# A change to a kernel

A Trainium2 kernel in raw Bass. Each change is traced through the code before it is run; then its result is given, and at the end why.

## The inputs

From the reference program:

~~~python
kernel_name = 'mk_gnn_preln_d4_gnn_r32_7d69ca'
~~~

The reference program's inputs, by name, type and shape:

~~~text
x: float32 [3125, 128]
src: int32 [100000]
dst: int32 [100000]
edge_attr_16: float32 [100000, 16]
L0_gnn_biclique_mask: float32 [128]
L0_gnn_W: float32 [128, 128]
L0_gnn_attn: float32 [128]
L1_gnn_W: float32 [128, 384]
L1_gnn_W_edge: float32 [16, 384]
L1_gnn_att_src: float32 [3, 128]
L1_gnn_att_dst: float32 [3, 128]
L1_gnn_att_edge: float32 [3, 128]
L1_gnn_gat_bias: float32 [384]
L1_gnn_lin_W: float32 [384, 128]
L1_gnn_lin_b: float32 [128]
L1_gnn_ln_g: float32 [128]
L1_gnn_ln_b: float32 [128]
L2_gnn_W: float32 [8, 128, 128]
L2_gnn_b: float32 [8, 128]
L2_gnn_W_dict: float32 [128, 8]
L2_gnn_b_dict: float32 [8]
L3_gnn_W_proj: float32 [128, 128]
L3_gnn_W_skip: float32 [128, 128]
L3_gnn_a_src: float32 [1, 8, 16]
L3_gnn_a_tgt: float32 [1, 8, 16]
~~~

## The kernel

This version passes the check below. Parts that the changes do not touch are left out, as marked.

~~~python
from contextlib import ExitStack
import concourse.bass as bass
from concourse import mybir
F32 = mybir.dt.float32
I32 = mybir.dt.int32
ALU = mybir.AluOpType
ACT = mybir.ActivationFunctionType
AX = mybir.AxisListType
P = 128
N = 3125
E = 100000
D = 128
# ... lines 13 to 20 left out
KW = 8
EA = 16
H1 = 3
H3 = 8
C3 = D // H3
K2 = 8
GROUP = 2
BODY = 32
HAND = 4
DEPTH = 2
# ... lines 31 to 35 left out
CH = STEPS // NCH
ACCW = H1 * D + 2 * H1
RW = D + KW
BIG = 1.0e37
LN_EPS = 1e-5
assert CH <= P and STEPS == NCH * CH and BODY % (HAND * DEPTH) == 0
def build_gnn(nc, x, src, dst, edge_attr, L0_mask, L0_W, L0_attn, L1_W, L1_We, L1_as, L1_ad, L1_ae,
              L1_gb, L1_lW, L1_lb, L1_g, L1_b, L2_W, L2_b, L2_Wd, L2_bd, L3_Wp, L3_Ws, L3_as, L3_at, out):
    ctx = ExitStack()
    with ctx:
        def sb(name, shape, dt=F32):
            return ctx.enter_context(nc.sbuf_tensor(name, shape, dt))
# ... lines 48 to 60 left out
        tables = [dram(f"table{L}", (NP, w)) for L, w in enumerate((D + 1, D + H1, D, D + H3))]
# ... lines 62 to 64 left out
        edge_rows = dram("edge_rows", (EP // P, P * KW))
        seeds = dram("seeds", (EP + NP, KW))
        seeds_edges = seeds[0:EP, :]
        xs = sb("xs", [P, NB, D])
        hs = sb("hs", [P, NB, D])
        A1 = sb("A1", [P, 2 * NP + NB * RW])
        A2 = sb("A2", [P, EC * KW])
        A3 = sb("A3", [P, STEPS * KW])
        a_edge = sb("a_edge", [P, EC, H1])
        gath = sb("gath", [P, BODY, RW])
        onehot = sb("onehot", [P, HAND * DEPTH, P])
        weighted = sb("weighted", [P, HAND * DEPTH, ACCW])
        idx_step = sb("idx_step", [P, STEPS + 2 * BODY], I32)
        idx_ring = sb("idx_ring", [P, 2, BODY], I32)
        dst_step = sb("dst_step", [P, STEPS + HAND])
        keep_f = sb("keep_f", [P, EC])
        scan_tmp = sb("scan_tmp", [P, EC])
        iota_row = sb("iota_row", [P, P])
        iota_p = sb("iota_p", [P, 1])
        iota_hi = sb("iota_hi", [P, NB])
        ident = sb("ident", [P, P])
        tri = sb("tri", [P, P])
        ones = sb("ones", [P, P])
        carry_row = sb("carry_row", [KW, 6, P + 1])
        carry_col = sb("carry_col", [P, 4, KW])
        blk_reg = sb("blk_reg", [1, GROUPS], I32)
        deg = sb("deg", [P, NB])
        seed_idx = sb("seed_idx", [P, NB], I32)
        small = sb("small", [P, 16, NB])
        scal = sb("scal", [P, 2 * KW, NB])
        row_pens = sb("row_pens", [H1, 2, STEPS])
        borders = sb("borders", [BODY, 2, 4, P])
# ... lines 97 to 103 stand in the diff
        row_b = sb("row_b", [H1, BODY + 1])
        row_col = sb("row_col", [BODY, 2, KW])
        edge_cols = sb("edge_cols", [P, 2, KW])
        last_max = sb("last_max", [P, KW])
        rescale = sb("rescale", [P, 3, KW])
        first_hot = sb("first_hot", [P, 1])
        pick_first = sb("pick_first", [P, P])
        pick_last = sb("pick_last", [P, P])
        wbuf = sb("wbuf", [P, 3 * 384])
        wnat = sb("wnat", [P, 384])
        bias_row = sb("bias_row", [P, D])
        ps = ctx.enter_context(nc.psum_tensor("ps", [P, 8, 512], F32))
        seed_vals = A2[:, 0:NB * KW].rearrange("p (b k) -> p b k", k=KW)
        SE = A2[:, :].rearrange("p (c k) -> p c k", k=KW)
        DB = A3[:, 0:EC * KW].rearrange("p (c k) -> p c k", k=KW)
        WS = A3[:, :].rearrange("p (s k) -> p s k", k=KW)
        tmp = A1[:, 0:NP].rearrange("p (b f) -> p b f", f=D)
        hT = A1[:, NP:2 * NP].rearrange("p (b f) -> p b f", f=D)
        tab = A1[:, 2 * NP:2 * NP + NB * RW].rearrange("p (b w) -> p b w", w=RW)
        hW = tab[:, :, 0:D]
        dve_chain = ctx.enter_context(nc.semaphore("dve_chain"))
        dve_count = [0]
        def link(dve, ins):
            dve_count[0] += 1
            ins.then_inc(dve_chain, 1)
            dve.wait_ge(dve_chain, dve_count[0])
        loaded = sem("loaded")
        pads_set = sem("pads_set")
        iota_set = sem("iota_set")
        pad_i = A2[0:1, 0:3 * PAD + 4].bitcast(I32)
        with nc.Block() as block:
            @block.sync
            def _(sp):
                sp.dma_start(src_flat.rearrange("a b -> (a b)")[0:E].unsqueeze(0), src.unsqueeze(0)).then_inc(loaded, 16)
                sp.dma_start(dst_flat.rearrange("a b -> (a b)")[0:E].unsqueeze(0), dst.unsqueeze(0)).then_inc(loaded, 16)
                sp.dma_start(dst_ext[1:E + 1].unsqueeze(0), dst.unsqueeze(0)).then_inc(loaded, 16)
# ... lines 140 to 142 left out
                sp.dma_start(src_flat.rearrange("a b -> (a b)")[E:EP].unsqueeze(0), pad_i[:, 0:PAD]).then_inc(loaded, 16)
                sp.dma_start(dst_flat.rearrange("a b -> (a b)")[E:EP].unsqueeze(0), pad_i[:, PAD:2 * PAD]).then_inc(loaded, 16)
                sp.dma_start(dst_ext[E + 1:EP + 2].unsqueeze(0), pad_i[:, PAD:2 * PAD + 1]).then_inc(loaded, 16)
                sp.dma_start(dst_ext[0:1].unsqueeze(0), pad_i[:, 2 * PAD + 2:2 * PAD + 3]).then_inc(loaded, 16)
                sp.dma_start(seeds.rearrange("(p a) k -> p (a k)", p=P), A3[:, 0:(EP + NP) * KW // P]).then_inc(loaded, 16)
                sp.wait_ge(loaded, 10 * 16)
            @block.vector
            def _(dve):
# ... lines 151 to 157 left out
                dve.memset(dst_step[:, STEPS:STEPS + HAND], -1.0)
# ... lines 159 to 161 left out
                dve.tensor_scalar(pick_first[:], iota_p[:, 0:1].broadcast_to([P, P]), 0.0, None, ALU.is_equal)
                dve.tensor_scalar(pick_last[:], iota_p[:, 0:1].broadcast_to([P, P]), float(P - 1), None, ALU.is_equal)
# ... lines 164 to 175 left out
        before = A2[0:NB, 2 * EC:3 * EC]
# ... lines 177 to 190 left out
        with nc.Block() as block:
            @block.sync
            def _(sp):
                sp.dma_start(prev_i, dst_ext[0:EP].rearrange("(p c) -> p c", p=P)).then_inc(plan_in, 16)
                sp.dma_start(cur_i, dst_ext[1:EP + 1].rearrange("(p c) -> p c", p=P)).then_inc(plan_in, 16)
                with nc.allow_non_contiguous_dma("one element per tile"):
                    sp.dma_start(last_i.unsqueeze(2), dst_flat[:, P - 1:P].unsqueeze(0)).then_inc(plan_in, 16)
# ... lines 198 to 221 left out
            def _(dve):
# ... lines 223 to 247 left out
                dve.tensor_copy(by_step, in_or_after.unsqueeze(2).broadcast_to([NB, GROUPS, GROUP])).then_inc(plan_ready, 1)
# ... lines 249 to 256 left out
                dve.tensor_copy(carry_col[:, 0, :], scan_tmp[:, 0:1].broadcast_to([P, KW]))
# ... lines 258 to 292 left out
        with nc.Block() as block:
            @block.gpsimd
            def _(pool):
                for c in range(NCH):
                    pool.indirect_dma_start(src_rows[0:CH, c * P:(c + 1) * P], None, src_flat,
                                            bass.IndirectOffsetOnAxis(ap=tile_i[0:CH, c:c + 1], axis=0)).then_inc(step_rows_in, 16)
                    pool.indirect_dma_start(dst_rows[0:CH, c * P:(c + 1) * P], None, dst_flat,
                                            bass.IndirectOffsetOnAxis(ap=tile_i[0:CH, c:c + 1], axis=0)).then_inc(step_rows_in, 16)
            @block.sync
            def _(sp):
                sp.dma_start(wnat[0:EA, :], L1_We).then_inc(w_in, 16)
                sp.dma_start(wbuf[0:EA, 0:384], L1_ae.rearrange("h c -> (h c)").unsqueeze(0).broadcast_to([EA, 384])).then_inc(w_in, 16)
# ... lines 305 to 311 left out
                for q in range(NQ):
# ... lines 313 to 316 left out
                    if here:
                        sp.dma_start(ea_in[FULL:FULL + 1, 0:here * P],
                                     ea_view[FULL * PER + q * EQ:FULL * PER + q * EQ + here, :].rearrange("t w -> (t w)").unsqueeze(0)).then_inc(ea_loaded, 16)
# ... lines 320 to 323 left out
                sp.dma_start(dst_by_step[0:1].unsqueeze(0), step_ends[:, 0:1]).then_inc(whole_out, 16)
                sp.dma_start(dst_by_step[1 + STEPS * P:2 + STEPS * P].unsqueeze(0), step_ends[:, 1:2]).then_inc(whole_out, 16)
# ... lines 326 to 329 left out
            def _(pe):
                pe.transpose(ps[0:KW, 0, 0:P], carry_col[:, 0, :], ident[:]).then_inc(carry_turned, 1)
# ... lines 332 to 352 left out
            def _(act):
                for q in range(NQ):
# ... lines 355 to 357 left out
                    act.copy(ea_T[:, 0:12 * P].rearrange("p (b c) -> p b c", c=512), ps[:, 3:6, :])
                    act.copy(ea_T[:, 12 * P:EQ * P], ps[:, 6, 0:2 * P]).then_inc(ea_kept, 1)
                    act.wait_ge(ae_done, q + 1)
                    act.copy(a_edge[:, q * EQ * 8:(q + 1) * EQ * 8, :].rearrange("p c h -> p (c h)"), ps[:, 7, 0:EQ * 24]).then_inc(ae_kept, 1)
            @block.vector
            def _(dve):
# ... lines 364 to 377 left out
                dve.tensor_copy(carry_row[:, 0, 0:P], ps[0:KW, 0, 0:P])
# ... lines 379 to 386 left out
        with nc.Block() as block:
            @block.sync
            def _(sp):
# ... lines 390 to 394 left out
                with nc.allow_non_contiguous_dma("one element per step"):
                    for way, e in ((0, P - 1), (1, 0)):
                        sp.dma_start(row_pens_out[way].rearrange("(c s) -> s c", c=NCH).unsqueeze(2),
                                     border_rows[0:CH, :, 2 + way, e:e + 1]).then_inc(borders_out, 16)
                sp.wait_ge(borders_out, 48)
                for k in range(H1):
                    sp.dma_start(pens_raw[k:k + 1, :, :], row_pens_out.unsqueeze(0)).then_inc(pens_in, 16)
                sp.wait_ge(pens_in, 16 * H1)
            @block.vector
            def _(dve):
# ... lines 405 to 409 left out
                for c in range(NCH):
                    f, b = border_rows[0:CH, c, 0, :], border_rows[0:CH, c, 1, :][:, ::-1]
                    dve.tensor_tensor_scan(border_rows[0:CH, c, 2, :], f, f, 0.0, ALU.min, ALU.min)
                    last = dve.tensor_tensor_scan(border_rows[0:CH, c, 3, :][:, ::-1], b, b, 0.0, ALU.min, ALU.min)
                last.then_inc(border_set, 1)
# ... lines 415 to 418 left out
        def per_node(v):
            return v.unsqueeze(2).broadcast_to([P, NB, D])
        def per_feature(v):
            return v.unsqueeze(1).broadcast_to([P, NB, D])
# ... lines 423 to 447 left out
        def keep_blocks(act, target, turned, kept, scale=None):
            for g in range(-(-NB // 4)):
# ... lines 450 to 452 left out
                act.activation(target[:, 4 * g:4 * g + n, :], got, ACT.Copy if scale is None else ACT.Identity,
                               scale=1.0 if scale is None else scale).then_inc(kept, 1)
        def scans(L, jobs):
# ... lines 456 to 459 left out
            def run(dve, k, job, out, initial):
                K, source, draft, target, factor, frow, op0, op1, neutral, rev = job
                way = slice(None, None, -1) if rev else slice(None)
                return dve.tensor_tensor_scan(out[:, way], factor[:][:, way], source(k)[:, way], initial, op0, op1)
            with nc.Block() as block:
                @block.vector
                def _(dve):
                    for n, job in enumerate(jobs):
                        K, source, draft, target, factor, frow, op0, op1, neutral, rev = job
                        for k in range(K):
                            link(dve, run(dve, k, job, draft(k), neutral))
                            end = draft(k)[:, 0:1] if rev else draft(k)[:, EC - 1:EC]
                            last = dve.tensor_copy(carry_col[:, n, k:k + 1], end)
                        last.then_inc(ends_ready, 1)
                    for n, job in enumerate(jobs):
                        K, source, draft, target, factor, frow, op0, op1, neutral, rev = job
# ... lines 476 to 486 left out
                        dve.sem_inc(starts_ready, 1)
                    for n, job in enumerate(jobs):
                        K, source, draft, target, factor, frow, op0, op1, neutral, rev = job
# ... lines 490 to 494 left out
                def _(pe):
                    for n, job in enumerate(jobs):
                        K = job[0]
# ... lines 498 to 507 left out
        def to_steps(L, K):
# ... lines 509 to 512 left out
            rows = A1[:, 0:NCH * P * KW].rearrange("p (c e k) -> p c e k", c=NCH, k=KW)
            with nc.Block() as block:
# ... lines 515 to 520 left out
                def _(pool):
                    pool.wait_ge(out_done, 16)
                    for c in range(NCH):
                        pool.indirect_dma_start(rows[0:CH, c, :, :].rearrange("p e k -> p (e k)"), None, edge_rows,
                                                bass.IndirectOffsetOnAxis(ap=tile_i[0:CH, c:c + 1], axis=0)).then_inc(chunk_in[c], 16)
# ... lines 526 to 536 left out
                def _(dve):
                    for c in range(NCH):
                        dve.wait_ge(chunk_turned, c + 1)
                        for g in range(-(-K // 4)):
                            n = min(4, K - 4 * g)
                            last = dve.tensor_copy(WS[:, c * CH:(c + 1) * CH, 4 * g:4 * g + n],
                                                   ps[:, (c % 2) * 2 + g, 0:n * CH].rearrange("p (k s) -> p s k", k=n))
                        last.then_inc(chunk_kept, 1)
        def row_pass(L, W):
            table = tables[L]
            width = table.shape[1]
            K = (1, H1, 0, H3)[L]
            HANDS = BODY // HAND
            BODIES = STEPS // BODY
            GPH = HAND // GROUP
            TURNS = {0: 5, 1: 5, 2: 0, 3: 2}[L]
            LINKS = {0: 6, 1: 9, 2: 0, 3: 3}[L]
            rows_in = [[sem(f"L{L}_rows_in{q}{h}") for h in range(HANDS)] for q in range(2)]
            borders_in = [sem(f"L{L}_borders_in{q}") for q in range(2)]
            idx_copied = sem(f"L{L}_idx_copied")
            rows_used = sem(f"L{L}_rows_used")
            dve_rows = sem(f"L{L}_dve_rows")
            extras_ready = sem(f"L{L}_extras_ready")
# ... lines 560 to 565 left out
            shifted_ready = sem(f"L{L}_shifted_ready")
            exponent_ready = sem(f"L{L}_exponent_ready")
            weights_ready = sem(f"L{L}_weights_ready")
            factor_ready = sem(f"L{L}_factor_ready")
            extras_copied = sem(f"L{L}_extras_copied")
            acc_scaled = sem(f"L{L}_acc_scaled")
            pool_turns = sem(f"L{L}_pool_turns")
            act_turns = sem(f"L{L}_act_turns")
            pe_turns = sem(f"L{L}_pe_turns")
            acc = A1[:, 0:NB * W].rearrange("p (b w) -> p b w", w=W)
            ring = [gath, A2[:, 0:BODY * RW].rearrange("p (s w) -> p s w", w=RW)]
            nmul = {0: D, 1: H1 * D, 2: 0, 3: D}[L]
# ... lines 578 to 583 left out
            with nc.Block() as block:
                @block.gpsimd
                def _(pool):
                    def body(i, q, last):
                        pool.wait_ge(idx_copied, i + 1)
                        pool.sem_inc(pool_turns, 1)
                        for h in range(HANDS):
                            if L == 2:
                                pool.wait_ge(flushed, i * (HANDS * GPH) + (h + 1) * GPH)
                            else:
                                pool.wait_ge(rows_used, i * HANDS + h + 1)
                            pool.sem_inc(pool_turns, 1)
                            if L == 1:
                                pool.wait_ge(dve_rows, i * HANDS + h + 1)
                                pool.sem_inc(pool_turns, 1)
                            for j in range(HAND):
                                s = h * HAND + j
                                pool.indirect_dma_start(ring[q][:, s, 0:width], None, table,
                                                        bass.IndirectOffsetOnAxis(ap=idx_ring[:, q, s:s + 1], axis=0)).then_inc(rows_in[q][h], 16)
                    loop(pool, body)
                @block.sync
                def _(sp):
                    if L > 1:
                        return
                    def load(i, q):
                        sp.dma_start(borders[:, q, :, :].rearrange("s a e -> s (a e)"), runs[bass.ds(i * BODY, BODY), :]).then_inc(borders_in[q], 16)
                    for q in range(2):
                        sp.dma_start(borders[:, q, :, :].rearrange("s a e -> s (a e)"), runs[q * BODY:(q + 1) * BODY, :]).then_inc(borders_in[q], 16)
                    with sp.Fori(0, BODIES // 2 - 1) as u:
                        for q in range(2):
                            sp.wait_ge(given, (u * 2 + q) * TURNS + 4)
                            load(u * 2 + q + 2, q)
                    for q in range(2):
                        sp.wait_ge(borders_in[q], 16 * (BODIES // 2))
                @block.scalar
                def _(act):
                    act.copy(idx_ring[:].rearrange("p a b -> p (a b)"), idx_step[:, 0:2 * BODY]).then_inc(idx_copied, 2)
# ... lines 621 to 661 stand in the diff
                        if L == 2:
                            return
                        for h in range(HANDS):
# ... lines 665 to 680 stand in the diff
                    link(dve, dve.memset(A1[:, 0:NB * W], 0.0))
                    if L < 2:
                        dve.memset(row_f[0:K, 0:BODY + 1], -BIG)
                        dve.memset(row_b[0:K, 0:BODY + 1], -BIG)
                        link(dve, dve.memset(last_max[:], -BIG))
                    if L == 1:
                        dve.sem_inc(dve_rows, 2 * HANDS)
                    if L == 3:
                        dve.sem_inc(rows_used, 2 * HANDS)
                        link(dve, dve.memset(carry_row[0:1, 3, 0:2], -BIG))
                    chain = [0]
                    def tie(i, ins):
                        chain[0] += 1
                        ins.then_inc(prep_chain, 1)
                        dve.wait_ge(prep_chain, i * LINKS + chain[0])
                    def hot(i, h):
                        dve.wait_ge(multiplied, i * HANDS + h + 1)
                        for j in range(HAND):
                            col = i * BODY + h * HAND + j
                            col = dst_step[:, col:col + 1] if isinstance(i, int) else dst_step[:, bass.ds(col, 1)]
                            last = dve.tensor_scalar(onehot[:, (h % DEPTH) * HAND + j, :], iota_row[:], col, None, ALU.is_equal)
                        last.then_inc(hot_ready, 1)
                    def steps_of(i, k0, k1):
                        return WS[:, i * BODY:(i + 1) * BODY, k0:k1] if isinstance(i, int) else WS[:, bass.ds(i * BODY, BODY), k0:k1]
                    def rows_landed(i, q):
                        for h in range(HANDS):
                            dve.wait_ge(rows_in[q][h], (i + 2 - q) * (8 * HAND))
                    def score(i, q):
                        rows_landed(i, q)
                        chain[0] = 0
                        if L == 0:
                            dve.tensor_copy(topped[:, :, 0:1], ring[q][:, :, D:D + 1]).then_inc(given, 1)
                            return
                        s = scores[:, :, 0:H1]
                        tie(i, dve.tensor_tensor(s, ring[q][:, :, D:D + H1], steps_of(i, 0, H1), ALU.add))
                        tie(i, dve.scalar_tensor_tensor(out=s, in0=s, scalar=0.2, in1=s, op0=ALU.mult, op1=ALU.max))
                        dve.tensor_tensor(topped[:], s, steps_of(i, H1, 2 * H1), ALU.max).then_inc(given, 1)
                    def run_maxima(i, q):
                        dve.wait_ge(borders_in[q], (i + 2 - q) * 8)
                        dve.wait_ge(turned, i * TURNS + 1)
                        for k in range(K):
                            v = ps[0:BODY, 4, k * P:(k + 1) * P]
                            dve.tensor_tensor_scan(run_f[:, k, :], borders[:, q, 0, :], v, -BIG, ALU.add, ALU.max)
                            last = dve.tensor_tensor_scan(run_b[:, k, :][:, ::-1], borders[:, q, 1, :][:, ::-1], v[:, ::-1], -BIG, ALU.add, ALU.max)
                        last.then_inc(given, 1)
                    def step_maxima(i, q):
# ... lines 727 to 729 left out
                        if isinstance(i, int):
                            pens_f, pens_b = row_pens[0:K, 0, start:start + BODY], row_pens[0:K, 1, turn:turn + BODY]
                        else:
                            pens_f, pens_b = row_pens[0:K, 0, bass.ds(start, BODY)], row_pens[0:K, 1, bass.ds(turn, BODY)]
# ... lines 734 to 736 left out
                    def join(i, q):
                        dve.wait_ge(turned, i * TURNS + 3)
                        tie(i, dve.tensor_copy(row_col[:, :, 0:K], ps[0:BODY, 5, 64:64 + 2 * KW].rearrange("s (a k) -> s a k", a=2)[:, :, 0:K]))
# ... lines 740 to 746 left out
                    def shift(i, q):
# ... lines 748 to 750 left out
                        first = dst_step[:, i * BODY:i * BODY + 1] if isinstance(i, int) else dst_step[:, bass.ds(i * BODY, 1)]
                        dve.tensor_copy(edge_cols[:, 0, K:K + 1], first)
                        dve.tensor_copy(edge_cols[:, 1, 0:K], got[:, BODY - 1, :]).then_inc(given, 1)
                        if L == 0:
                            dve.tensor_tensor(shifted[:, :, 0:1], topped[:, :, 0:1], got, ALU.subtract).then_inc(shifted_ready, 1)
                            return
                        dve.tensor_tensor(shifted[:, :, 0:H1], scores[:, :, 0:H1], got, ALU.subtract)
                        tie(i, dve.tensor_tensor(shifted[:, :, H1:2 * H1], steps_of(i, H1, 2 * H1), got, ALU.subtract))
                        dve.tensor_tensor(shifted[:, :, H1:2 * H1], shifted[:, :, H1:2 * H1],
                                          steps_of(i, 2 * H1, 2 * H1 + 1).broadcast_to([P, BODY, H1]), ALU.add).then_inc(shifted_ready, 1)
                    def exponent(i, q):
                        dve.wait_ge(turned, i * TURNS + 5)
                        dve.tensor_scalar(first_hot[:], ps[:, 7, K:K + 1], iota_p[:, 0:1], None, ALU.is_equal)
                        tie(i, dve.tensor_tensor(rescale[:, 0, 0:K], last_max[:, 0:K], ps[:, 7, 0:K], ALU.subtract))
                        dve.tensor_scalar(rescale[:, 0, 0:K], rescale[:, 0, 0:K], 0.0, None, ALU.min).then_inc(exponent_ready, 1)
                        tie(i, dve.tensor_copy(last_max[:, 0:K], ps[:, 7, 16:16 + K]))
                    def score3(i, q):
                        rows_landed(i, q)
                        chain[0] = 0
                        tie(i, dve.tensor_tensor(scores[:], ring[q][:, :, D:D + H3], steps_of(i, 0, H3), ALU.add))
                        tie(i, dve.scalar_tensor_tensor(out=scores[:], in0=scores[:], scalar=0.2, in1=scores[:], op0=ALU.mult, op1=ALU.max))
                        dve.tensor_reduce(last_max[:, 0:1], scores[:], AX.XY, ALU.max).then_inc(given, 1)
                    def top3(i, q):
                        dve.wait_ge(turned, i * TURNS + 1)
                        dve.tensor_copy(carry_row[0:1, 3, 1:2], carry_row[0:1, 3, 0:1])
                        tie(i, dve.tensor_reduce(carry_row[0:1, 3, 2:3], ps[0:1, 4, 0:P], AX.X, ALU.max))
                        dve.tensor_tensor(carry_row[0:1, 3, 0:1], carry_row[0:1, 3, 2:3], carry_row[0:1, 3, 1:2], ALU.max).then_inc(given, 1)
                    def shift3(i, q):
                        dve.wait_ge(turned, i * TURNS + 2)
                        dve.tensor_scalar(rescale[:, 2, 0:1], ps[:, 5, 0:1], -1.0, None, ALU.mult)
# ... lines 781 to 788 stand in the diff
                        if L == 3:
                            dve.wait_ge(flushed, (i + 2) * (HANDS * GPH))
                            dve.tensor_scalar(A1[:, 0:NB * W], A1[:, 0:NB * W], rescale[:, 1, 0:1], None, ALU.mult).then_inc(acc_scaled, 1)
                            return
                        dve.scalar_tensor_tensor(out=rescale[:, 2, 0:K], in0=rescale[:, 1, 0:K], scalar=-1.0,
                                                 in1=first_hot[:].broadcast_to([P, K]), op0=ALU.add, op1=ALU.mult).then_inc(acc_scaled, 1)
                        dve.wait_ge(acc_scaled, i * 3 + 1)
                        dve.tensor_scalar(rescale[:, 2, 0:K], rescale[:, 2, 0:K], 1.0, None, ALU.add).then_inc(acc_scaled, 1)
                        b = group_block(i, 0)
                        dve.wait_ge(acc_scaled, i * 3 + 2)
                        if L == 0:
                            a = acc[:, bass.ds(b, 1), 0:D + 1].rearrange("p o w -> p (o w)")
                            dve.wait_ge(flushed, (i + 2) * (HANDS * GPH))
                            dve.tensor_scalar(a, a, rescale[:, 2, 0:1], None, ALU.mult).then_inc(acc_scaled, 1)
                            return
                        dve.wait_ge(flushed, (i + 2) * (HANDS * GPH))
                        a = acc[:, bass.ds(b, 1), 0:H1 * D].rearrange("p o (k f) -> p (o k) f", k=H1)
                        dve.tensor_tensor(a, a, rescale[:, 2, 0:K].unsqueeze(2).broadcast_to([P, H1, D]), ALU.mult)
                        a = acc[:, bass.ds(b, 1), H1 * D:W].rearrange("p o (a k) -> p (o a) k", a=2)
                        dve.tensor_tensor(a, a, rescale[:, 2, 0:K].unsqueeze(1).broadcast_to([P, 2, H1]), ALU.mult).then_inc(acc_scaled, 1)
                    def group_block(i, g):
                        gg = i * (BODY // GROUP) + g
# ... lines 811 to 834 stand in the diff
                            for g in range(GPH):
                                b = group_block(i, h * GPH + g)
                                a = acc[:, bass.ds(b, 1), :].rearrange("p o w -> p (o w)")
                                if g == 0:
                                    dve.wait_ge(multiplied, i * HANDS + h + 1 + DEPTH)
                                    if h == 0 and L != 2:
                                        dve.wait_ge(acc_scaled, (i + 1) * (2 if L == 3 else 3))
                                dve.wait_ge(flushed, i * (HANDS * GPH) + h * GPH + g + 2 * HANDS * GPH)
                                dve.tensor_tensor(a, a, ps[:, (h % DEPTH) * GPH + g, 0:W], ALU.add).then_inc(flushed, 1)
                            if h in stages[L] and not last:
                                stages[L][h](i + 1, 1 - q)
# ... lines 846 to 851 stand in the diff
                    pe.sem_inc(multiplied, DEPTH)
                    pe.sem_inc(flushed, 2 * HANDS * GPH)
                    def after(i, n):
                        pe.wait_ge(given, i * TURNS + n)
                        pe.sem_inc(pe_turns, 1)
                    def turn_scores(i, q):
                        after(i, 1)
                        for k in range(K):
                            mm = pe.transpose(ps[0:BODY, 4, k * P:(k + 1) * P], topped[:, :, k], ident[:])
                        mm.then_inc(turned, 1)
                    def turn_ends(i, q):
                        after(i, 2)
                        pe.transpose(ps[0:K, 5, 0:BODY], run_f[:, 0:K, P - 1], ident[0:BODY, 0:BODY])
                        pe.transpose(ps[0:K, 5, BODY:2 * BODY], run_b[:, 0:K, 0], ident[0:BODY, 0:BODY]).then_inc(turned, 1)
                    def turn_rows(i, q):
                        after(i, 3)
                        pe.transpose(ps[0:BODY, 5, 64:64 + K], row_f[0:K, 0:BODY], ident[0:K, 0:K])
                        pe.transpose(ps[0:BODY, 5, 64 + KW:64 + KW + K], row_b[0:K, 1:BODY + 1], ident[0:K, 0:K]).then_inc(turned, 1)
                    def turn_back(i, q):
                        after(i, 4)
                        for k in range(K):
                            mm = pe.transpose(ps[:, 6, k * BODY:(k + 1) * BODY], run_f[:, k, :], ident[0:BODY, 0:BODY])
                        mm.then_inc(turned, 1)
                    def spread(i, q):
                        after(i, 5)
                        pe.matmul(ps[:, 7, 0:K + 1], pick_first[:], edge_cols[:, 0, 0:K + 1], start=True, stop=True)
                        pe.matmul(ps[:, 7, 16:16 + K], pick_last[:], edge_cols[:, 1, 0:K], start=True, stop=True).then_inc(turned, 1)
                    def turn_top3(i, q):
                        after(i, 1)
                        pe.transpose(ps[0:1, 4, 0:P], last_max[:, 0:1], ident[:]).then_inc(turned, 1)
# ... lines 882 to 889 stand in the diff
                            pe.wait_ge(hot_ready, i * HANDS + h + 1)
                            if L == 2:
                                pe.wait_ge(rows_in[q][h], (i + 2 - q) * (8 * HAND))
                            else:
                                pe.wait_ge(rows_used, i * HANDS + h + 1 + 2 * HANDS)
# ... lines 895 to 901 stand in the diff
                                mm = pe.matmul(ps[:, (h % DEPTH) * GPH + j // GROUP, 0:W], onehot[:, s, :], rhs,
                                               start=(j % GROUP == 0), stop=(j % GROUP == GROUP - 1))
                            mm.then_inc(multiplied, 1)
                            if h in stages[L] and not last:
                                stages[L][h](i + 1, 1 - q)
                    for h in sorted(stages[L]):
                        stages[L][h](0, 0)
                    loop(pe, body)
            return acc
        def node_products(pe, lhs, rhs, width, ready, done, per_bank=4):
            pe.wait_ge(*ready)
            for b in range(NB):
                mm = pe.matmul(ps[:, 2 + b // per_bank, (b % per_bank) * width:(b % per_bank + 1) * width], lhs[:, b, :], rhs, start=True, stop=True)
            mm.then_inc(done, 1)
        TG = -(-NB // 4)
        def wide_products(pe, lhs, rhs, kept, done, used):
            for b in range(NB):
                g = b // 4
                if b % 4 == 0:
                    pe.wait_ge(kept, TG)
                    if g >= 2:
                        pe.wait_ge(used, g - 1)
                mm = pe.matmul(ps[:, 2 + g % 2, (b % 4) * P:(b % 4 + 1) * P], lhs[:, b, :], rhs, start=True, stop=True)
                if b % 4 == 3 or b == NB - 1:
                    mm.then_inc(done, 1)
        def bank_squares(g):
            n = min(4, NB - 4 * g)
            return slice(4 * g, 4 * g + n), ps[:, 2 + g % 2, 0:n * P].rearrange("p (b f) -> p b f", f=P)
# ... lines 930 to 939 left out
        with nc.Block() as block:
            @block.sync
            def _(sp):
                sp.dma_start(wnat[:, 0:P], L0_W).then_inc(a0_in, 16)
                with nc.allow_non_contiguous_dma("one column"):
                    sp.dma_start(mask_col, L0_mask.unsqueeze(1)).then_inc(a0_in, 16)
                sp.dma_start(attn_bc[:], L0_attn.unsqueeze(0).broadcast_to([P, D])).then_inc(a0_in, 16)
# ... lines 947 to 964 left out
            def _(act):
                std_root(act, a0_root, a0_rooted)
                act.wait_ge(a0_in, 48)
                keep_blocks(act, hT, a0_turned, a0_kept, scale=mask_col)
# ... lines 969 to 975 left out
        with nc.Block() as block:
            @block.vector
            def _(dve):
# ... lines 979 to 981 left out
                dve.memset(SE[:, :, 5:KW], 0.0)
# ... lines 983 to 1015 left out
        def scatter_seeds(pool, done):
            for b in range(NB):
                pool.indirect_dma_start(seeds, bass.IndirectOffsetOnAxis(ap=seed_idx[:, b:b + 1], axis=0),
# ... lines 1019 to 1021 left out
        U = wbuf[:, 1152 - 2 * H1:1152]
# ... lines 1023 to 1027 left out
        with nc.Block() as block:
            @block.sync
            def _(sp):
                sp.dma_start(wnat[:], L1_W).then_inc(a1_in, 16)
                sp.dma_start(att_bc[:, 0:384], L1_as.rearrange("h c -> (h c)").unsqueeze(0).broadcast_to([P, 384])).then_inc(a1_in, 16)
                sp.dma_start(att_bc[:, 384:768], L1_ad.rearrange("h c -> (h c)").unsqueeze(0).broadcast_to([P, 384])).then_inc(a1_in, 16)
# ... lines 1034 to 1039 left out
            def _(dve):
                dve.memset(A2[:, 0:NB * KW], 0.0)
# ... lines 1042 to 1046 left out
                for k in range(2):
                    u_prod = u_prods[:, k * 384:(k + 1) * 384]
                    link(dve, dve.tensor_tensor(u_prod, wnat[:], att_bc[:, k * 384:(k + 1) * 384], ALU.mult))
                    last = dve.tensor_reduce(U[:, k * H1:(k + 1) * H1], u_prod.rearrange("p (h c) -> p h c", c=D), AX.X, ALU.add)
                last.then_inc(a1_u, 1)
# ... lines 1052 to 1070 left out
        with nc.Block() as block:
            @block.sync
            def _(sp):
                sp.dma_start(A3[:, 0:EC * KW], seeds_edges.rearrange("(p c) k -> p (c k)", p=P)).then_inc(db1_in, 16)
                sp.wait_ge(db1_in, 16)
        copy_down(1, 2 * H1)
        with nc.Block() as block:
            @block.vector
            def _(dve):
# ... lines 1080 to 1082 left out
                dve.memset(SE[:, :, 2 * H1 + 1:KW], 0.0)
# ... lines 1084 to 1095 left out
        with nc.Block() as block:
            @block.sync
            def _(sp):
                sp.dma_start(lin.rearrange("p (h o) -> p h o", h=H1), L1_lW.rearrange("(h c) o -> c h o", h=H1)).then_inc(f1_in, 16)
                with nc.allow_non_contiguous_dma("three columns"):
                    sp.dma_start(gb_col.unsqueeze(2), L1_gb.rearrange("(h c) -> c h", h=H1).unsqueeze(2)).then_inc(f1_in, 16)
                sp.wait_ge(f1_wt, 1)
                for row, v in ((g_bc, L1_g), (b_bc, L1_b), (lb_bc, L1_lb)):
                    sp.dma_start(row, v.unsqueeze(0).broadcast_to([P, D])).then_inc(f1_late, 16)
                sp.wait_ge(f1_late, 48)
            @block.vector
            def _(dve):
                none, den, rec = small[:, 0, :], small[:, 1, :], small[:, 2, :]
                link(dve, dve.tensor_scalar(none, deg[:], 0.0, None, ALU.is_equal))
                for k in range(H1):
# ... lines 1111 to 1117 left out
                    for b in range(NB):
                        last = dve.scalar_tensor_tensor(out=mean[:, b, :], in0=hs[:, b, :], scalar=wl[:, b:b + 1], in1=mean[:, b, :],
                                                        op0=ALU.mult, op1=ALU.add)
                    last.then_inc(f1_mean, 1)
# ... lines 1122 to 1124 left out
                dve.tensor_copy(gb_wide.rearrange("p (h m) -> p h m", h=H1), gb_col.unsqueeze(2).broadcast_to([P, H1, P])).then_inc(f1_wk, 1)
# ... lines 1126 to 1140 left out
            def _(act):
                for b in range(NB):
# ... lines 1143 to 1145 left out
                    act.copy(aggT[:, (b % 2) * 384:(b % 2 + 1) * 384], ps[:, b % 2, 0:384]).then_inc(f1_kept, 1)
# ... lines 1147 to 1185 left out
        with nc.Block() as block:
            @block.sync
            def _(sp):
                sp.dma_start(Wd, L2_Wd).then_inc(a2_in, 16)
                sp.dma_start(bd_bc, L2_bd.unsqueeze(0).broadcast_to([P, K2])).then_inc(a2_in, 16)
                write_table(sp, 2, hs[:], (a2_scaled, 1), a2_table)
            @block.vector
            def _(dve):
# ... lines 1194 to 1199 left out
                link(dve, dve.tensor_tensor(coef2, got, bd_bc.unsqueeze(1).broadcast_to([P, NB, K2]), ALU.add))
                link(dve, dve.tensor_reduce(small[:, 3, :], coef2, AX.X, ALU.max))
                link(dve, dve.tensor_tensor(coef2, coef2, small[:, 3, :].unsqueeze(2).broadcast_to([P, NB, K2]), ALU.subtract))
                dve.sem_inc(a2_shift, 1)
# ... lines 1204 to 1207 left out
                dve.tensor_tensor(coef2, coef2, small[:, 5, :].unsqueeze(2).broadcast_to([P, NB, K2]), ALU.mult)
                dve.tensor_tensor(hs[:], hs[:], per_node(dis), ALU.mult).then_inc(a2_scaled, 1)
            @block.scalar
            def _(act):
# ... lines 1212 to 1215 left out
                act.activation(coef2, coef2, ACT.Exp).then_inc(a2_exp, 1)
# ... lines 1217 to 1229 left out
        with nc.Block() as block:
            @block.sync
            def _(sp):
                sp.dma_start(W2.rearrange("p (k o) -> p k o", k=K2), L2_W.rearrange("k i o -> i k o")).then_inc(f2_in, 16)
                sp.dma_start(b2_bc, L2_b.rearrange("k o -> (k o)").unsqueeze(0).broadcast_to([P, K2 * D])).then_inc(f2_in, 16)
# ... lines 1235 to 1254 left out
            def _(act):
                keep_blocks(act, aT, f2_turned, f2_kept)
                for b in range(NB):
# ... lines 1258 to 1260 left out
                    for k in range(K2):
                        last = act.activation(scaled[:, b % 2, k * D:(k + 1) * D], biased[:, b % 2, k * D:(k + 1) * D], ACT.Relu,
                                              scale=coef2[:, b, k:k + 1])
                    last.then_inc(f2_scaled, 1)
# ... lines 1265 to 1281 left out
        with nc.Block() as block:
            @block.sync
            def _(sp):
                sp.dma_start(Wp, L3_Wp).then_inc(a3_in, 16)
                sp.dma_start(Wsk, L3_Ws).then_inc(a3_in, 16)
                sp.dma_start(att3[:, 0:D], L3_as.rearrange("o h c -> o (h c)").broadcast_to([P, D])).then_inc(a3_in, 16)
                sp.dma_start(att3[:, D:2 * D], L3_at.rearrange("o h c -> o (h c)").broadcast_to([P, D])).then_inc(a3_in, 16)
# ... lines 1289 to 1294 left out
            def _(dve):
# ... lines 1296 to 1303 left out
                by_head = tmp.rearrange("p b (k c) -> p b k c", c=C3)
                link(dve, dve.tensor_tensor(tmp, hW, per_feature(att3[:, 0:D]), ALU.mult))
                link(dve, dve.tensor_reduce(tab[:, :, D:D + H3], by_head, AX.X, ALU.add))
# ... lines 1307 to 1318 left out
        with nc.Block() as block:
            @block.sync
            def _(sp):
                sp.dma_start(A3[:, 0:EC * KW], seeds_edges.rearrange("(p c) k -> p (c k)", p=P)).then_inc(db3_in, 16)
                sp.wait_ge(db3_in, 16)
        copy_down(3, H3)
        edge_no = A1[:, 0:EC]
        w3_iota = sem("w3_iota")
        with nc.Block() as block:
# ... lines 1328 to 1331 left out
            def _(dve):
                dve.wait_ge(w3_iota, 1)
                link(dve, dve.tensor_scalar(scan_tmp[:], edge_no, float(E), -BIG, ALU.is_ge, ALU.mult))
                dve.tensor_tensor(SE, DB, scan_tmp[:].unsqueeze(2).broadcast_to([P, EC, KW]), ALU.add)
        to_steps(3, H3)
        acc = row_pass(3, D + H3)
# ... lines 1338 to 1341 left out
        with nc.Block() as block:
            @block.vector
            def _(dve):
                den = scal[:, 0:H3, :].rearrange("p k b -> p (k b)").rearrange("p (b k) -> p b k", k=H3)
                rec = scal[:, H3:2 * H3, :].rearrange("p k b -> p (k b)").rearrange("p (b k) -> p b k", k=H3)
                dve.memset(small[:, 0, 0:1], 0.0).then_inc(f3_start, 1)
                link(dve, dve.tensor_scalar(den, acc[:, :, D:D + H3], 1e-16, None, ALU.add))
                link(dve, dve.reciprocal(rec, den))
                link(dve, dve.tensor_tensor(z.rearrange("p b (k c) -> p b k c", c=C3), acc[:, :, 0:D].rearrange("p b (k c) -> p b k c", c=C3),
                                            rec.unsqueeze(3).broadcast_to([P, NB, H3, C3]), ALU.mult))
# ... lines 1352 to 1361 left out
            def _(act):
                keep_blocks(act, hT3, f3_turned, f3_kept)
                act.wait_ge(f3_low, 1)
                act.activation(tmp, tmp, ACT.Exp).then_inc(f3_exp, 1)
# ... lines 1366 to 1398 left out
~~~

## The check

Each version is built for the chip and then run in the instruction-level simulator with its race detector on. The run must end, and the outputs must be finite and agree with the reference within bounds. A version can fail by a data race, a semaphore race, a deadlock, NaN or inf, wrong values, a read of memory that it has not written, or a refusal by the build. The simulator fills memory that was never written with NaN and refuses most reads of bytes that still belong to an earlier tile. The race detector takes semaphore waits and drains, with what follows from them, as order. Queue order serves between TensorE's matmuls and transposes, except in the row-tile case below; on another engine it does not order a compute instruction's write after an earlier compute instruction's read, whatever the distance. It also counts as data races, when nothing orders them, two engines on one PSUM bank and 32-partition quadrant, reads included; two matmuls from different row tiles of one tiling mode into one bank and quadrant; and two Pool instructions in which different Q7 cores both read or both write the same 16 partitions, the cores being counted from each operand's start partition. A wait on an engine's compute instruction covers its earlier compute instructions. Most reads of SBUF or PSUM bytes last written under another tensor's name are refused, padding included.

## Change 1, to the kernel above

~~~diff
--- before.py
+++ after.py
@@ -97,7 +97,7 @@
         scores = sb("scores", [P, BODY, KW])
         topped = sb("topped", [P, BODY, H1])
         shifted = sb("shifted", [P, BODY, KW])
-        weights = sb("weights", [P, BODY, KW])
+        weights = sb("weights", [P, 2, BODY, KW])
         run_f = sb("run_f", [BODY, H1, P])
         run_b = sb("run_b", [BODY, H1, P])
         row_f = sb("row_f", [H1, BODY + 1])
@@ -621,41 +621,40 @@
                     if L < 2:
                         act.sem_inc(rows_used, 2 * HANDS)
                     if L == 3:
-                        act.sem_inc(extras_ready, 1)
+                        act.sem_inc(extras_ready, 2 * HANDS)
+                    def weigh_edges(i, q):
+                        act.wait_ge(shifted_ready, i + 1)
+                        act.sem_inc(act_turns, 1)
+                        act.wait_ge(rows_used, i * HANDS + HANDS)
+                        act.sem_inc(act_turns, 1)
+                        if L == 1:
+                            act.wait_ge(dve_rows, i * HANDS + HANDS)
+                            act.sem_inc(act_turns, 1)
+                        if L == 3:
+                            act.wait_ge(extras_ready, i * HANDS + HANDS)
+                            act.sem_inc(act_turns, 1)
+                            act.activation(weights[:, q], scores[:], ACT.Exp, bias=rescale[:, 2, 0:1]).then_inc(weights_ready, 1)
+                            return
+                        n = 2 * H1 if L == 1 else 1
+                        act.activation(weights[:, q, :, 0:n], shifted[:, :, 0:n], ACT.Exp).then_inc(weights_ready, 1)
+                        if L == 0:
+                            steps = WS[:, i * BODY:(i + 1) * BODY, 1:5] if isinstance(i, int) else WS[:, bass.ds(i * BODY, BODY), 1:5]
+                            act.copy(weights[:, q, :, 1:5], steps).then_inc(extras_copied, 1)
+                    def factor(i, q):
+                        if L < 2:
+                            act.wait_ge(exponent_ready, i + 1)
+                            act.sem_inc(act_turns, 1)
+                        act.activation(rescale[:, 1, 0:K], rescale[:, 0, 0:K], ACT.Exp).then_inc(factor_ready, 1)
                     def body(i, q, last):
                         if L == 2:
                             for h in range(HANDS):
                                 act.wait_ge(rows_in[q][h], (i + 2 - q) * (8 * HAND))
                                 act.sem_inc(act_turns, 1)
-                        if L < 2:
-                            act.wait_ge(shifted_ready, i + 1)
-                            act.sem_inc(act_turns, 1)
-                            act.wait_ge(rows_used, i * HANDS + 2 * HANDS)
-                            act.sem_inc(act_turns, 1)
-                            if L == 1:
-                                act.wait_ge(dve_rows, i * HANDS + 2 * HANDS)
-                                act.sem_inc(act_turns, 1)
-                            n = 2 * H1 if L == 1 else 1
-                            act.activation(weights[:, :, 0:n], shifted[:, :, 0:n], ACT.Exp).then_inc(weights_ready, 1)
-                            act.wait_ge(exponent_ready, i + 1)
-                            act.sem_inc(act_turns, 1)
-                            act.activation(rescale[:, 1, 0:K], rescale[:, 0, 0:K], ACT.Exp).then_inc(factor_ready, 1)
+                        else:
                             act.wait_ge(weights_ready, i + 1)
                             act.sem_inc(act_turns, 1)
-                            if L == 0:
-                                act.copy(weights[:, :, 1:5], WS[:, bass.ds(i * BODY, BODY), 1:5]).then_inc(extras_copied, 1)
-                                act.wait_ge(extras_copied, i + 1)
-                                act.sem_inc(act_turns, 1)
-                        if L == 3:
-                            act.wait_ge(shifted_ready, i + 1)
-                            act.sem_inc(act_turns, 1)
-                            act.activation(rescale[:, 1, 0:1], rescale[:, 0, 0:1], ACT.Exp).then_inc(factor_ready, 1)
-                            act.wait_ge(rows_used, i * HANDS + 2 * HANDS)
-                            act.sem_inc(act_turns, 1)
-                            act.wait_ge(extras_ready, i * HANDS + 1)
-                            act.sem_inc(act_turns, 1)
-                            act.activation(weights[:], scores[:], ACT.Exp, bias=rescale[:, 2, 0:1]).then_inc(weights_ready, 1)
-                            act.wait_ge(weights_ready, i + 1)
+                        if L == 0:
+                            act.wait_ge(extras_copied, i + 1)
                             act.sem_inc(act_turns, 1)
                         act.copy(idx_ring[:, q, :], idx_step[:, bass.ds(i * BODY + 2 * BODY, BODY)] if not isinstance(i, int) else
                                  idx_step[:, min(i + 2, BODIES) * BODY:min(i + 2, BODIES) * BODY + BODY]).then_inc(idx_copied, 1)
@@ -665,16 +664,22 @@
                             act.wait_ge(multiplied, i * HANDS + h + 1)
                             act.sem_inc(act_turns, 1)
                             slot = (h % DEPTH) * HAND
-                            act_last = act.copy(weighted[:, slot:slot + HAND, nmul:W], weights[:, h * HAND:(h + 1) * HAND, 0:W - nmul])
+                            act_last = act.copy(weighted[:, slot:slot + HAND, nmul:W], weights[:, q, h * HAND:(h + 1) * HAND, 0:W - nmul])
                             if L == 3:
                                 act_last.then_inc(extras_ready, 1)
-                                continue
-                            for j in range(HAND):
-                                for k in range(1 if L == 0 else H1 - 1):
-                                    s = h * HAND + j
-                                    act_last = act.activation(weighted[:, slot + j, k * D:(k + 1) * D], ring[q][:, s, 0:D], ACT.Copy,
-                                                              scale=weights[:, s, k:k + 1])
-                            act_last.then_inc(rows_used, 1)
+                            else:
+                                for j in range(HAND):
+                                    for k in range(1 if L == 0 else H1 - 1):
+                                        s = h * HAND + j
+                                        act_last = act.activation(weighted[:, slot + j, k * D:(k + 1) * D], ring[q][:, s, 0:D], ACT.Copy,
+                                                                  scale=weights[:, q, s, k:k + 1])
+                                act_last.then_inc(rows_used, 1)
+                            if h == 0:
+                                factor(i, q)
+                        if not last:
+                            weigh_edges(i + 1, 1 - q)
+                    if L != 2:
+                        weigh_edges(0, 0)
                     loop(act, body)
                 @block.vector
                 def _(dve):
@@ -781,8 +786,8 @@
                         dve.tensor_copy(edge_cols[:, 0, 0:2], ps[:, 5, 0:2]).then_inc(acc_scaled, 1)
                         dve.wait_ge(acc_scaled, i * 2 + 1)
                         dve.tensor_tensor(rescale[:, 0, 0:1], edge_cols[:, 0, 1:2], edge_cols[:, 0, 0:1], ALU.subtract).then_inc(shifted_ready, 1)
-                    stages = {0: {2: score, 3: run_maxima, 4: step_maxima, 5: join, 6: shift, 7: exponent},
-                              2: {}, 3: {4: score3, 5: top3, 6: shift3}}
+                    stages = {0: {1: score, 2: run_maxima, 3: step_maxima, 4: join, 5: shift, 6: exponent},
+                              2: {}, 3: {3: score3, 4: top3, 5: shift3}}
                     stages[1] = stages[0]
                     def scale_acc(i):
                         dve.wait_ge(factor_ready, i + 1)
@@ -811,24 +816,25 @@
                         col = blk_reg[0:1, gg:gg + 1] if isinstance(gg, int) else blk_reg[0:1, bass.ds(gg, 1)]
                         return dve.value_load(col, min_val=0, max_val=NB - 1)
                     def weigh(i, q, h):
+                        if h == 0:
+                            dve.wait_ge(weights_ready, i + 1)
                         dve.wait_ge(multiplied, i * HANDS + h + 1)
                         for j in range(HAND):
                             s, slot = h * HAND + j, (h % DEPTH) * HAND + j
                             if L == 1:
                                 ins = dve.tensor_scalar(weighted[:, slot, (H1 - 1) * D:H1 * D], ring[q][:, s, 0:D],
-                                                        weights[:, s, H1 - 1:H1], None, ALU.mult)
+                                                        weights[:, q, s, H1 - 1:H1], None, ALU.mult)
                             else:
                                 ins = dve.tensor_tensor(weighted[:, slot, 0:D].rearrange("p (k c) -> p k c", c=C3),
                                                         ring[q][:, s, 0:D].rearrange("p (k c) -> p k c", c=C3),
-                                                        weights[:, s, :].unsqueeze(2).broadcast_to([P, H3, C3]), ALU.mult)
+                                                        weights[:, q, s, :].unsqueeze(2).broadcast_to([P, H3, C3]), ALU.mult)
                         ins.then_inc(dve_rows if L == 1 else rows_used, 1)
                     def body(i, q, last):
-                        if L in (1, 3):
-                            dve.wait_ge(weights_ready, i + 1)
-                            weigh(i, q, 0)
                         for h in range(HANDS):
                             if L in (1, 3) and h + 1 < HANDS:
                                 weigh(i, q, h + 1)
+                            elif L in (1, 3) and not last:
+                                weigh(i + 1, 1 - q, 0)
                             hot(i, h + 1)
                             if h == 0 and L != 2:
                                 scale_acc(i)
@@ -846,6 +852,8 @@
                     hot(0, 0)
                     for h in sorted(stages[L]):
                         stages[L][h](0, 0)
+                    if L in (1, 3):
+                        weigh(0, 0, 0)
                     loop(dve, body)
                 @block.tensor
                 def _(pe):
@@ -882,8 +890,8 @@
                     def spread3(i, q):
                         after(i, 2)
                         pe.matmul(ps[:, 5, 0:2], ones[0:1, :], carry_row[0:1, 3, 0:2], start=True, stop=True).then_inc(turned, 1)
-                    stages = {0: {3: turn_scores, 4: turn_ends, 5: turn_rows, 6: turn_back, 7: spread},
-                              2: {}, 3: {5: turn_top3, 6: spread3}}
+                    stages = {0: {2: turn_scores, 3: turn_ends, 4: turn_rows, 5: turn_back, 6: spread},
+                              2: {}, 3: {4: turn_top3, 5: spread3}}
                     stages[1] = stages[0]
                     def body(i, q, last):
                         for h in range(HANDS):
@@ -895,7 +903,7 @@
                             if L == 1:
                                 pe.wait_ge(dve_rows, i * HANDS + h + 1 + 2 * HANDS)
                             if L == 3:
-                                pe.wait_ge(extras_ready, i * HANDS + h + 2)
+                                pe.wait_ge(extras_ready, i * HANDS + h + 1 + 2 * HANDS)
                             for j in range(HAND):
                                 s = (h % DEPTH) * HAND + j
                                 rhs = ring[q][:, h * HAND + j, 0:D] if L == 2 else weighted[:, s, 0:W]
~~~

### Trace

1. Hunks in order.
- `weights` becomes `[P, 2, BODY, KW]`.
- ScalarE: `extras_ready` is seeded with 16 instead of 1. `weigh_edges(i, q)` and `factor(i, q)` are split out of `body`. `weigh_edges(i + 1, 1 - q)` runs at the end of a body and `weigh_edges(0, 0)` before the loop. `factor` runs after h = 0.
- VectorE: stages move one `h` earlier. `weigh` gains the `weights_ready` wait at h = 0, and `weigh(i + 1, 1 - q, 0)` runs at h = 7, with `weigh(0, 0, 0)` before the loop.
- TensorE: stages move one earlier, and the `extras_ready` wait becomes `i * HANDS + h + 1 + 2 * HANDS`.

2. Space. HANDS = 8 and NB = 25. `a_edge` is filled in NQ pieces of 112 columns, which suggests EC = 784; STEPS near 832 is likely, though both definitions are left out. Bytes per partition:
- xs and hs 25600, A1 39200, A2 25088, A3 26624, a_edge 9408, gath 17408, onehot 4096, weighted 12480: 159904.
- idx_step, idx_ring and dst_step 7184, keep_f and scan_tmp 6272, iotas 616, three squares 1536, carries 3224, blk_reg 1664, deg and seed_idx 200, small and scal 3200: 183800.
- row_pens 6656, borders 4096, scores, topped and shifted 2432, weights 2048: 199032.
- run 3072, row_f and row_b 264, five small ones 260, picks 1024, wbuf 4608, wnat 1536, bias_row 512: 210308.

The Trainium skill's SBUF page gives about 208 KiB usable, that is 212992. Counting only the printed tensors, at most about 2.5 KiB remain, on inferred constants.

3. Can ScalarE overwrite `weights[:, q]` while body i-2 still reads it? `act.wait_ge(rows_used, i * HANDS + HANDS)` starts from a seed of 16. After all of body i-2 the value is 16 + 8(i-1) = 8i + 8, so the wait covers exactly that body. For i = 0 and 1 it asks 8 and 16, which the seed meets. In L = 1 VectorE's reads are covered by `dve_rows` with the same numbers. In L = 3 `rows_used` covers VectorE and `extras_ready` (seed 16) covers ScalarE's own copies. In L = 0 only ScalarE reads `weights`. No slot is reused early.

4. Reads after writes of `weights`. ScalarE's body waits `weights_ready, i + 1`, and in L = 0 also `extras_copied, i + 1`. VectorE waits `weights_ready` in `weigh` at h == 0, and later h follow in program order. Columns written: 5 (L = 0), 6 (L = 1), 8 (L = 3). Each matches W - nmul, so no unwritten column is read.

5. Is `scores` or `shifted` overwritten while `weigh_edges(i)` reads it?
- L = 3: `score3(i+1)` is at h = 3 of body i. VectorE passed `weights_ready, i + 1` in `weigh(i, q, 0)` at h = 7 of body i-1, or in the prologue for i = 0.
- L = 1: the same wait stands before `score(i+1)` and `shift(i+1)`.
- L = 0 has no such wait. `shift(i+1)` at h = 5 follows `scale_acc(i)`, whose `factor_ready, i + 1` comes from a ScalarE instruction after `weigh_edges(i)`, and a wait covers the engine's earlier instructions.

The bias `rescale[:, 2, 0:1]` in L = 3 is rewritten by `shift3(i+1)` at h = 5, again after the `weights_ready` wait.

6. `rescale` slots 0 and 1. `factor(i)` reads slot 0. Its next writer is `exponent(i+1)` at h = 6, or `shift3(i+1)` at h = 5, and both follow the `factor_ready` wait at h = 0. Slot 1 was last read by `scale_acc(i-1)`. ScalarE waits `exponent_ready, i + 1` for L < 2, signalled at h = 6 of body i-1, after that read. `factor` has no wait in L = 3: does anything order it? `weigh_edges(i)` already waited `shifted_ready, i + 1`, raised by `shift3(i)` after `scale_acc(i-1)`; that supplies both the data and the order.

7. `idx_ring[:, q]` is rewritten early in a ScalarE body. Have the gathers of body i landed? `weights_ready, i + 1` follows `shifted_ready, i + 1`, which follows `rows_landed(i, q)`. L = 2 retains its own `rows_in` waits.

8. Gathers for score one hand earlier. `score(i+1)` at VectorE h = 1 needs Pool body i+1: `rows_used` of 8(i+1)+8 = 16+8i, body i-1 consumed, and `idx_copied` of i+2, made by ScalarE at the start of body i-1. ScalarE finishes body i-1 on `multiplied` 8i, which is TensorE group 8i-3. None of this depends on VectorE passing h = 1 of body i. In L = 3 `weigh(i-1, q, 7)` was issued at h = 6 of body i-1.

9. Deadlock at the new h = 7 call. `weigh(i+1, 1-q, 0)` waits `weights_ready, i + 2`. ScalarE must finish body i's copies, the last at `multiplied` 8i+8, six groups of body i done. It then needs `shifted_ready, i + 2`, raised at VectorE h = 5. `multiplied` 8(i+1)+1 needs TensorE through h = 6, whose `hot_ready` 8i+7 and weighted rows were produced at VectorE h = 5. TensorE's h = 6 `spread` wants `given` 5 from `shift` at h = 5. No cycle. The last body skips both calls through `not last`.

10. `scale_acc(i)` now waits for `factor(i)` behind ScalarE's h = 0 work. That work needs `multiplied` 8i+1, group 8i-2 done, and `exponent_ready` from body i-1. Both are already reachable.

11. Stage pairing. VectorE 1..6 and TensorE 2..6 retain the former offset: `turn_scores` at TensorE h = 2 needs hot_ready 8i+3 from VectorE h = 1, then `run_maxima` at h = 2 waits `turned` 1. L = 3 pairs 3/4, 4/4, 5/5 as before. Banks 4 to 7 still hand over through `given` and `turned`, while accumulation stays on banks 0 to 3.

12. `weighted` slots. The h = 7 call writes slots 0 to 3. `multiplied` 8i+9 minus seed 2 is 8i+7 groups, so group h = 6, their last reader, is done. TensorE's `extras_ready` of 8i+h+17 against seed 16 means copy h is finished. Each of these semaphores has one incrementing engine.

13. VectorE's own write after read. `topped` in L = 0 is read in `shift(i)` and written in `score(i+1)`, with the ties of `exponent(i)` between them. `first_hot` is read in `scale_acc(i)` and rewritten at h = 6, after the wait on `acc_scaled`, `(i + 1) * 3`. Both close.

14. Operands. `weights[:, q, s, k:k + 1]` is `[P, 1]` in SBUF, and `weights[:, q]` is `[P, 32, 8]` like `scores`. `steps` takes a plain slice for an int and `bass.ds` otherwise. All are legal. The `loop` helper is left out.

15. Weighing. No fault is found. The riskiest new access is ScalarE's early write of `weights[:, 1 - q]`, closed by `act.wait_ge(rows_used, i * HANDS + HANDS)` and its `dve_rows` and `extras_ready` companions. What remains uncertain is the space margin and the unseen lines. The forecast is a pass.

Verdict before the run: it passes the check (chance of passing: 87 in 100).

### Result

The version read memory that it had not written, or went out of bounds.

~~~text
RuntimeError: Attempt to read data for sbuf tensor rescale (id: 46) accessed memory that's partially uninitialized
~~~

## Trying a fix

The message names a read of `rescale` of which some bytes were never written. `factor` reads `rescale[:, 0, 0:K]`. K is 1 and H1 = 3 in L = 0 and 1, where `exponent` writes just those columns, but H3 = 8 in L = 3. There `shift3` writes only `rescale[:, 0, 0:1]`, so at best columns 0 to 2 hold data and columns 3 to 7 were written by no printed line. The change merged the L = 3 line, which had `0:1`, into the `0:K` line. Step 6 checked the order, not the width. The repair must give L = 3 its one column back. Narrowing the read fits better than filling the columns, since `scale_acc` uses only `rescale[:, 1, 0:1]`. No other printed read of `rescale` has this slip.

~~~diff
--- before.py
+++ after.py
@@ -645,5 +645,6 @@
                             act.wait_ge(exponent_ready, i + 1)
                             act.sem_inc(act_turns, 1)
-                        act.activation(rescale[:, 1, 0:K], rescale[:, 0, 0:K], ACT.Exp).then_inc(factor_ready, 1)
+                        n = K if L < 2 else 1
+                        act.activation(rescale[:, 1, 0:n], rescale[:, 0, 0:n], ACT.Exp).then_inc(factor_ready, 1)
                     def body(i, q, last):
                         if L == 2:
~~~

In L = 3 `factor` now reads and writes column 0 alone, which `shift3` wrote before raising the `shifted_ready` count that ScalarE awaits in `weigh_edges`. L = 0 and 1 keep their widths, and no wait, count or byte of space changes. The remaining risk is a second fault in L = 3 hidden by the early stop, such as in the `extras_ready` counts; those, recounted with the seed of 16, agree. Chance of passing: 92 in 100.

The patched version passed the check.

The run confirms that the width was the fault and that no second one stood behind it in this check; the patched version was not run on a chip. The patch cures the fault: the read of unwritten columns is gone. It adds no order and gives up neither overlap nor any part of the change, since `scale_acc` in L = 3 uses `rescale[:, 1, 0:1]`. Zeroing columns 3 to 7 of slot 0 on VectorE ahead of `shift3(0, 0)`, so that the `shifted_ready` wait covers it, should also serve; that was not run.

## Why change 1 failed

The rule that decides the case comes from the stated check: memory that was never written may not be read by a compute instruction such as this activation, even where nothing uses the result. Before the change the L = 3 branch was protected by its own width, `rescale[:, 1, 0:1], rescale[:, 0, 0:1]`.

On a chip (not run) the outputs would likely be unharmed. ScalarE would put the exponential of leftover bytes into columns 3 to 7 of slot 1, and the L = 3 `scale_acc` uses only `rescale[:, 1, 0:1]`. Each column is computed element by element, so column 0 is unaffected. On the printed lines only the checker objects.

The trace in hindsight. Step 6 failed. It asked only whether anything orders `factor` in L = 3, and concluded that the `shifted_ready` wait "supplies both the data and the order". The wait does supply the order, and the patched version passed without a new one. It supplies the data for column 0 alone. The step called the operand "slot 0" throughout and never put K = 8 into `0:K`.

The diff showed the mismatch between the removed branch for L = 3 and the merged line, and `K = (1, H1, 0, H3)[L]` and the writer in `shift3` are printed too. Step 4 did this width comparison for `weights` (5, 6 and 8 columns), but it was not repeated for `rescale`. Step 14 checked operand forms without `factor`'s extents, so step 15's "No fault is found" rested on that gap.

To carry over. When per-layer branches are merged into one helper, evaluate every symbolic slice width for each layer that reaches it, and compare it with the columns that the layer's writers, and earlier layers, have filled. A wait that orders the producer does not show that the whole slice was produced.
